# A change to a kernel

A Trainium2 kernel in Tile. Each change is traced through the code before it is run; then its result is given, and at the end why.

## The inputs

From the reference program:

~~~python
kernel_name = 'mk_cond_resid_d2_seqx_r2_08221c'
_drawn_inputs = setup_inputs
def setup_inputs(seed: int=0):
    np.random.seed(seed)
    _w = jnp.asarray
    def _rec_inputs():
        import jax
        import jax.numpy as jnp
        _rk = jax.random.key(seed)
        x = -0.0003929 + 0.9999 * jax.random.normal(jax.random.fold_in(_rk, 1), (4, 1024, 1024), jnp.float32)
        _lenS = 1024 - jax.random.randint(jax.random.fold_in(_rk, 7), (4,), 0, max(1, 1024 // 4) + 1, jnp.int32)
        _lenS2 = 1024 - jax.random.randint(jax.random.fold_in(_rk, 8), (4,), 0, max(1, 1024 // 4) + 1, jnp.int32)
        cond_2048 = 0.00782532 + 1.00527 * jax.random.normal(jax.random.fold_in(_rk, 11), (4, 1024), jnp.float32)
        return (x, cond_2048)
    x, cond_2048 = _rec_inputs()
    def _L0_cond_setup():
        import jax, jax.numpy as jnp
        import numpy as np
        HEADS = 16
        EPS = 1e-06
        def _rms_norm(x, g):
            xf = x.astype(jnp.float32)
            y = xf * jax.lax.rsqrt(jnp.mean(xf * xf, axis=-1, keepdims=True) + EPS)
            return y.astype(x.dtype) * g
        key = jax.random.key(seed)
        ks = jax.random.split(key, 6)
        b, n, dim, emb_dim = (4, 1024, 1024, 1024)
        d_head = dim // HEADS
        return {'x': jax.random.normal(ks[0], (b, n, dim), jnp.float32), 'emb': jax.random.normal(ks[1], (b, 1, emb_dim), jnp.float32), 'W_emb': jax.random.normal(ks[2], (emb_dim, 2 * dim), jnp.float32) * emb_dim ** (-0.5), 'b_emb': jnp.zeros((2 * dim,), jnp.float32), 'g_norm': jnp.ones((dim,), jnp.float32), 'W_qkv': jax.random.normal(ks[3], (dim, 3 * dim), jnp.float32) * dim ** (-0.5), 'g_q': jnp.ones((d_head,), jnp.float32), 'g_k': jnp.ones((d_head,), jnp.float32), 'W_out': jax.random.normal(ks[4], (dim, dim), jnp.float32) * dim ** (-0.5)}
    _L0_cond_all = _L0_cond_setup()
    _L0_cond_in = {k: v for k, v in _L0_cond_all.items() if k in ('W_emb', 'b_emb', 'g_norm', 'W_qkv', 'g_q', 'g_k', 'W_out')}
    del _L0_cond_all
    def _L1_cond_setup():
        import jax, jax.numpy as jnp
        import numpy as np
        key = jax.random.key(seed)
        k1, k2, k3 = jax.random.split(key, 3)
        B, L, D, K = (4, 2048, 1024, 4)
        x = jax.random.normal(k1, (B, L, D), dtype=jnp.float32)
        w = jax.random.normal(k2, (K, 1, D), dtype=jnp.float32) * 0.1
        b = jax.random.normal(k3, (D,), dtype=jnp.float32) * 0.1
        return {'x': x, 'w': w, 'b': b}
    _L1_cond_all = _L1_cond_setup()
    _L1_cond_in = {k: v for k, v in _L1_cond_all.items() if k in ('b',)}
    del _L1_cond_all
    return {'x': x, 'cond_2048': cond_2048, 'L0_cond_W_emb': _L0_cond_in['W_emb'], 'L0_cond_b_emb': _L0_cond_in['b_emb'], 'L0_cond_g_norm': _L0_cond_in['g_norm'], 'L0_cond_W_qkv': _L0_cond_in['W_qkv'], 'L0_cond_g_q': _L0_cond_in['g_q'], 'L0_cond_g_k': _L0_cond_in['g_k'], 'L0_cond_W_out': _L0_cond_in['W_out'], 'L1_cond_b': _L1_cond_in['b']}
def setup_inputs(seed=0):
    import zlib
    import numpy as np
    out = dict(_drawn_inputs(seed))
    spreads = {'L0_cond_b_emb': (0.0, 0.1),
     'L0_cond_g_norm': (1.0, 0.578),
     'L0_cond_g_q': (1.0, 0.6),
     'L0_cond_g_k': (1.0, 0.6)}
    factors = {}
    for name, (base, spread) in spreads.items():
        noise = np.random.default_rng([zlib.crc32(name.encode()), seed]).standard_normal(out[name].shape)
        drawn = base * np.exp(spread * noise) if base else spread * noise
        out[name] = jnp.asarray(drawn.astype(out[name].dtype))
    for name, factor in factors.items():
        out[name] = (out[name] * factor).astype(out[name].dtype)
    return out
~~~

## The kernel

This version passes the check below.

~~~python
import math
from contextlib import ExitStack
from itertools import accumulate
import concourse.bass as bass
import concourse.tile as tile
from concourse import bass_isa, mybir
from concourse.masks import make_identity
from concourse._compat import with_exitstack
F32 = mybir.dt.float32
AF = mybir.ActivationFunctionType
ALU = mybir.AluOpType
AX = mybir.AxisListType
P = 128
HEADS = 16
EPS = 1e-06
@with_exitstack
def kernel_body(
    ctx: ExitStack,
    tc: tile.TileContext,
    x: bass.AP,
    cond: bass.AP,
    w_emb: bass.AP,
    b_emb: bass.AP,
    g_norm: bass.AP,
    w_qkv: bass.AP,
    g_q: bass.AP,
    g_k: bass.AP,
    w_out: bass.AP,
    conv_b: bass.AP,
    out: bass.AP,
):
    nc = tc.nc
    B, N, DIM = x.shape
    D = DIM // HEADS
    NJ = DIM // P
    NT = N // P
    HN = N // 2
    HT = NT // 2
    TAPS = cond.shape[0]
    PAD = TAPS - 1
    W3 = 3 * P
    KH = NJ // 2
    assert 2 * D == P and HN == 512 and B == TAPS
    const = ctx.enter_context(tc.tile_pool(name="const", bufs=1))
    wpool = ctx.enter_context(tc.tile_pool(name="wpool", bufs=1))
    apool = ctx.enter_context(tc.tile_pool(name="apool", bufs=1))
    small = ctx.enter_context(tc.tile_pool(name="small", bufs=2))
    ps_s = ctx.enter_context(tc.tile_pool(name="ps_s", bufs=2, space=bass.MemoryType.PSUM))
    ps_m = ctx.enter_context(tc.tile_pool(name="ps_m", bufs=3, space=bass.MemoryType.PSUM))
    ps_a = ctx.enter_context(tc.tile_pool(name="ps_a", bufs=1, space=bass.MemoryType.PSUM))
    engines = {
        mybir.EngineType.PE,
        mybir.EngineType.DVE,
        mybir.EngineType.Activation,
        mybir.EngineType.Pool,
    }
    ctx.enter_context(tc.manual_schedule(engines=engines))
    pending = []
    def defer(n, key, step):
        pending.append([n, key, step])
    def tick():
        for entry in pending:
            entry[0] -= 1
        for entry in [e for e in pending if e[0] <= 0]:
            pending.remove(entry)
            entry[2]()
    def need(*key):
        for entry in [e for e in pending if e[1] == key]:
            pending.remove(entry)
            entry[2]()
    turn = [0]
    def evacuate(dst, src):
        turn[0] ^= 1
        if turn[0]:
            nc.scalar.copy(dst, src)
        else:
            nc.vector.tensor_copy(dst, src)
    ident = const.tile([P, P], F32, name="ident")
    make_identity(nc, ident)
    ones = const.tile([P, D], F32, name="ones")
    nc.vector.memset(ones, 1.0)
    R_COND, R_G, R_CB, R_BE = 0, TAPS * NJ, (TAPS + 1) * NJ, (TAPS + 2) * NJ
    R_GQ = R_BE + 2 * NJ
    NR = R_GQ + 2
    rows = apool.tile([P, HN], F32, tag="junk", name="rows", bufs=1)[:NR, :P]
    nc.sync.dma_start(rows[R_COND:R_G, :], cond.rearrange("k (j p) -> (k j) p", p=P))
    nc.sync.dma_start(rows[R_G:R_CB, :], g_norm.rearrange("(j p) -> j p", p=P))
    nc.sync.dma_start(rows[R_CB:R_BE, :], conv_b.rearrange("(j p) -> j p", p=P))
    nc.sync.dma_start(rows[R_BE:R_GQ, :], b_emb.rearrange("(j p) -> j p", p=P))
    for i, g in enumerate((g_q, g_k)):
        for h in range(2):
            nc.sync.dma_start(rows[R_GQ + i : R_GQ + i + 1, h * D : (h + 1) * D], g.rearrange("(o d) -> o d", o=1))
    cols_ps = ps_m.tile([P, 512], F32, tag="m", name="cols_ps")
    nc.tensor.transpose(cols_ps[:, :NR], rows, ident[:NR, :NR])
    cols = const.tile([P, NR], F32, name="cols")
    nc.vector.tensor_copy(cols, cols_ps[:, :NR])
    condT = apool.tile([P, HN], F32, tag="rec", name="condT", bufs=1)
    condT = condT[:, : NJ * B].rearrange("p (j b) -> p j b", b=B)
    nc.vector.tensor_copy(condT, cols[:, R_COND:R_G].rearrange("p (b j) -> p j b", j=NJ))
    gqk = const.tile([P, 1], F32, name="gqk")
    nc.vector.scalar_tensor_tensor(
        gqk,
        cols[:, R_GQ : R_GQ + 1],
        1.0 / math.sqrt(D),
        cols[:, R_GQ + 1 : R_GQ + 2],
        ALU.mult,
        ALU.mult,
    )
    tap_self = const.tile([P, NJ], F32, name="tap_self")
    nc.vector.tensor_scalar_add(tap_self, cols[:, R_COND + PAD * NJ : R_G], 1.0)
    halo = const.tile([P, NJ, PAD], F32, name="halo")
    mod_sb = []
    for g in range(2):
        mod_ps = ps_s.tile([P, 2, HN], F32, tag="s", name=f"mod_ps_{g}")
        for k in range(NJ):
            we = apool.tile([P, 2, HN], F32, tag="sp", name=f"we_{g}_{k}", bufs=9)
            nc.sync.dma_start(
                we, w_emb[k * P : (k + 1) * P, g * DIM : (g + 1) * DIM].rearrange("p (h d) -> p h d", h=2)
            )
            for h in range(2):
                nc.tensor.matmul(
                    mod_ps[:B, h, :], condT[:, k, :], we[:, h, :], start=(k == 0), stop=(k == NJ - 1)
                )
        mod_sb.append(apool.tile([P, DIM], F32, tag=("mx", "sum")[g], name=f"mod_sb_{g}", bufs=1))
        evacuate(mod_sb[g][:B, :], mod_ps[:B].rearrange("p h d -> p (h d)"))
    modT_ps = ps_m.tile([P, 512], F32, tag="m", name="modT_ps")[:, : 2 * NJ * B]
    for c in range(2 * NJ):
        nc.tensor.transpose(
            modT_ps[:, c * B : (c + 1) * B], mod_sb[c // NJ][:B, c % NJ * P : (c % NJ + 1) * P], ident[:B, :B]
        )
    mod = const.tile([P, 2 * NJ, B], F32, name="mod")
    nc.vector.tensor_add(
        mod,
        modT_ps.rearrange("p (c b) -> p c b", b=B),
        cols[:, R_BE:R_GQ].unsqueeze(2).to_broadcast([P, 2 * NJ, B]),
    )
    gain = mod[:, :NJ, :]
    nc.vector.scalar_tensor_tensor(
        gain,
        mod[:, :NJ, :],
        1.0,
        cols[:, R_G:R_CB].unsqueeze(2).to_broadcast([P, NJ, B]),
        ALU.add,
        ALU.mult,
    )
    class Quarter:
        def __init__(self, b, q):
            self.b, self.q = b, q
        def load(self):
            b, q = self.b, self.q
            self.xt = {}
            for i in range(2):
                t0 = (2 * q + i) * P
                for g in range(2):
                    xt = apool.tile([P, HN], F32, tag="xt", name=f"xt_{b}_{q}_{i}_{g}", bufs=4)
                    nc.sync.dma_start(xt, x[b, t0 : t0 + P, g * HN : (g + 1) * HN])
                    self.xt[i, g] = xt
            defer(2, ("x", b, q), self.squares)
            defer(3, ("x", b, q), self.root)
            defer(4, ("x", b, q), self.scale)
        def squares(self):
            b, q = self.b, self.q
            self.ss = small.tile([P, 2, 2], F32, tag="ss", name=f"ss_{b}_{q}")
            for i in range(2):
                for g in range(2):
                    sq = apool.tile([P, HN], F32, tag="junk", name=f"xsq_{b}_{q}_{i}_{g}", bufs=1)
                    nc.scalar.activation(sq, self.xt[i, g], AF.Square, accum_out=self.ss[:, i, g : g + 1])
        def root(self):
            self.rn = small.tile([P, 2], F32, tag="rn", name=f"rn_{self.b}_{self.q}")
            nc.vector.tensor_add(self.rn, self.ss[:, :, 0], self.ss[:, :, 1])
            nc.vector.tensor_scalar(self.rn, self.rn, 1.0 / DIM, EPS, ALU.mult, ALU.add)
            nc.scalar.activation(self.rn, self.rn, AF.Sqrt)
        def scale(self):
            nc.vector.reciprocal(self.rn, self.rn)
            for i in range(2):
                for g in range(2):
                    nc.vector.tensor_scalar_mul(self.xt[i, g], self.xt[i, g], self.rn[:, i : i + 1])
        def chunks(self, g):
            b, q = self.b, self.q
            need("x", b, q)
            if g == 0:
                self.xnT = apool.tile([P, NJ, 2 * P], F32, tag="xnT", name=f"xnT_{b}_{q}", bufs=4)
            tp = ps_m.tile([P, 2, 2 * P], F32, tag="m", name=f"xtp_{b}_{q}_{g}")
            for jj in range(2):
                j = 2 * g + jj
                for i in range(2):
                    nc.tensor.transpose(
                        tp[:, jj, i * P : (i + 1) * P],
                        self.xt[i, j // KH][:, j % KH * P : (j % KH + 1) * P],
                        ident,
                    )
            for jj in range(2):
                j = 2 * g + jj
                dst = self.xnT[:, j, :]
                s, t = gain[:, j, b : b + 1], mod[:, NJ + j, b : b + 1]
                if jj:
                    nc.scalar.activation(dst, tp[:, jj, :], AF.Identity, bias=t, scale=s)
                else:
                    nc.vector.tensor_scalar(dst, tp[:, jj, :], s, t, ALU.mult, ALU.add)
    class Pair:
        def __init__(self, b, c):
            self.b, self.c = b, c
            self.qk = {}
        def load(self):
            b, c = self.b, self.c
            self.w = []
            for kh in range(2):
                w = wpool.tile([P, KH, W3], F32, tag="w", name=f"w_{b}_{c}_{kh}", bufs=3)
                for s in range(3):
                    col = s * DIM + c * P
                    nc.sync.dma_start(
                        w[:, :, s * P : (s + 1) * P],
                        w_qkv[kh * HN : (kh + 1) * HN, col : col + P].rearrange("(k p) d -> p k d", p=P),
                    )
                self.w.append(w)
        def begin(self):
            b, c = self.b, self.c
            self.v = apool.tile([P, NT, P], F32, tag="v", name=f"v_{b}_{c}", bufs=3)
            self.qT, self.kT = {}, {}
        def project(self, t, kh):
            b, c = self.b, self.c
            if kh == 0:
                self.pm = ps_m.tile([P, 512], F32, tag="m", name=f"pqkv_{b}_{c}_{t}")
            pm = self.pm
            for k in range(kh * KH, (kh + 1) * KH):
                nc.tensor.matmul(
                    pm[:, :W3],
                    quarters[b, t // 2].xnT[:, k, t % 2 * P : (t % 2 + 1) * P],
                    self.w[k // KH][:, k % KH, :],
                    start=(k == 0),
                    stop=(k == NJ - 1),
                )
            if kh == 0:
                return
            g = t // HT
            if t % HT == 0:
                self.qk[g] = apool.tile([P, HT, 2 * P], F32, tag="qk", name=f"qk_{b}_{c}_{g}", bufs=2)
            nc.scalar.copy(self.qk[g][:, t % HT, :], pm[:, : 2 * P])
            nc.vector.tensor_copy(self.v[:, t, :], pm[:, 2 * P : W3])
            if t % HT == HT - 1:
                for n, step in ((1, self.squares), (2, self.sums), (3, self.root), (4, self.scale)):
                    defer(n, ("qk", b, c, g), lambda step=step: step(g))
        def squares(self, g):
            qk = self.qk[g].rearrange("p t (h d) -> p (t h) d", d=D)
            self.sq = []
            for i in range(2):
                sq = apool.tile([P, 2 * HT, D], F32, tag="x", name=f"sq_{self.b}_{self.c}_{g}_{i}", bufs=6)
                nc.scalar.activation(sq, qk[:, 2 * HT * i : 2 * HT * (i + 1), :], AF.Square)
                self.sq.append(sq)
        def sums(self, g):
            self.ms = small.tile([P, 4 * HT], F32, tag="ms", name=f"ms_{self.b}_{self.c}_{g}")
            for i in range(2):
                nc.vector.tensor_reduce(self.ms[:, 2 * HT * i : 2 * HT * (i + 1)], self.sq[i], AX.X, ALU.add)
            nc.vector.tensor_scalar(self.ms, self.ms, 1.0 / D, EPS, ALU.mult, ALU.add)
        def root(self, g):
            nc.scalar.activation(self.ms, self.ms, AF.Sqrt)
        def scale(self, g):
            qk = self.qk[g].rearrange("p t (h d) -> p (t h) d", d=D)
            nc.vector.reciprocal(self.ms, self.ms)
            nc.vector.tensor_mul(qk, qk, self.ms.unsqueeze(2).to_broadcast([P, 4 * HT, D]))
        def transposes(self, g, s):
            b, c = self.b, self.c
            need("qk", b, c, g)
            tp = ps_m.tile([P, HN], F32, tag="m", name=f"qkt_{b}_{c}_{g}_{s}")
            for i in range(HT):
                nc.tensor.transpose(
                    tp[:, i * P : (i + 1) * P], self.qk[g][:, i, s * P : (s + 1) * P], ident
                )
            tag = ("qT", "kT")[s]
            dst = apool.tile([P, HN], F32, tag=tag, name=f"{tag}_{b}_{c}_{g}", bufs=3)
            if s:
                nc.vector.tensor_scalar_mul(dst, tp, gqk)
            else:
                nc.scalar.copy(dst, tp)
            (self.qT, self.kT)[s][g] = dst
    class Unit:
        def __init__(self, pr, half):
            self.pr, self.half = pr, half
            self.name = f"{pr.b}_{pr.c}_{half}"
            self.sp = []
        def scores(self, kts):
            pr = self.pr
            for kt in kts:
                ps = ps_s.tile([P, 2, HN], F32, tag="s", name=f"s_{self.name}_{kt}")
                for h in range(2):
                    nc.tensor.matmul(
                        ps[:, h, :],
                        pr.kT[kt // HT][h * D : (h + 1) * D, kt % HT * P : (kt % HT + 1) * P],
                        pr.qT[self.half][h * D : (h + 1) * D, :],
                        start=True,
                        stop=True,
                    )
                sp = apool.tile([P, 2, HN], F32, tag="sp", name=f"sp_{self.name}_{kt}", bufs=9)
                nc.scalar.copy(sp, ps)
                self.sp.append(sp)
                if kt:
                    defer(1, ("mx", self.name), lambda kt=kt: self.running(kt))
        def running(self, kt):
            if kt == 1:
                self.mx = apool.tile([P, 2, HN], F32, tag="mx", name=f"mx_{self.name}", bufs=1)
            nc.vector.tensor_max(self.mx, self.mx if kt > 1 else self.sp[0], self.sp[kt])
        def maximum(self):
            need("mx", self.name)
            self.mb = apool.tile([P, 2, HN], F32, tag="mb", name=f"mb_{self.name}", bufs=1)
            nc.gpsimd.partition_all_reduce(
                self.mb.rearrange("p h q -> p (h q)"),
                self.mx.rearrange("p h q -> p (h q)"),
                P,
                bass_isa.ReduceOp.max,
            )
        def broadcast(self):
            mb = ps_s.tile([P, 2, HN], F32, tag="s", name=f"mbp_{self.name}")
            nc.scalar.copy(mb, self.mb)
            self.mb = mb
            self.sum = apool.tile([P, 2, HN], F32, tag="sum", name=f"sum_{self.name}", bufs=1)
        def softmax(self, kts):
            for kt in kts:
                sp = self.sp[kt]
                nc.vector.tensor_sub(sp, sp, self.mb)
                nc.scalar.activation(sp, sp, AF.Exp)
                if kt:
                    nc.gpsimd.tensor_tensor(self.sum, self.sum if kt > 1 else self.sp[0], sp, ALU.add)
        def values(self, kts):
            if kts[0] == 0:
                self.pav = ps_a.tile([P, HN], F32, tag="a", name=f"pav_{self.name}")
            for kt in kts:
                for h in range(2):
                    nc.tensor.matmul(
                        self.pav[h * D : (h + 1) * D, :],
                        self.pr.v[:, kt, h * D : (h + 1) * D],
                        self.sp[kt][:, h, :],
                        start=(kt == 0),
                        stop=(kt == NT - 1),
                    )
        def finish(self):
            b, c = self.pr.b, self.pr.c
            tot = ps_m.tile([P, HN], F32, tag="m", name=f"tot_{self.name}")
            for h in range(2):
                nc.tensor.matmul(
                    tot[h * D : (h + 1) * D, :], ones, self.sum[:, h, :], start=True, stop=True
                )
            rec = apool.tile([P, HN], F32, tag="rec", name=f"rec_{self.name}", bufs=1)
            nc.vector.reciprocal(rec, tot)
            oT = apool.tile([P, HN], F32, tag="oT", name=f"oT_{self.name}", bufs=22)
            nc.vector.tensor_mul(oT, self.pav, rec)
            oTs[b, c, self.half] = oT
    class Out:
        def __init__(self, b, j, half):
            self.b, self.j, self.half = b, j, half
            self.name = f"{b}_{j}_{half}"
        def load(self):
            b, j, half = self.b, self.j, self.half
            js = slice(j * P, (j + 1) * P)
            self.xc = apool.tile([P, HT, P], F32, tag="x", name=f"xc_{self.name}", bufs=6)
            nc.sync.dma_start(
                self.xc, x[b, half * HN : (half + 1) * HN, js].rearrange("(t p) d -> p t d", p=P)
            )
            self.w = []
            for kh in range(2):
                w = wpool.tile([P, KH, P], F32, tag="wo", name=f"wo_{self.name}_{kh}", bufs=3)
                nc.sync.dma_start(w, w_out[kh * HN : (kh + 1) * HN, js].rearrange("(k p) d -> p k d", p=P))
                self.w.append(w)
            defer(4, ("wo", self.name), self.diagonal)
        def diagonal(self):
            d = self.w[self.j // KH][:, self.j % KH, :]
            nc.vector.tensor_add(d, d, ident)
        def residual(self):
            xp = ps_m.tile([P, 512], F32, tag="m", name=f"xp_{self.name}")
            for i in range(HT):
                nc.tensor.transpose(xp[:, i * P : (i + 1) * P], self.xc[:, i, :], ident)
            self.x1 = apool.tile([P, PAD + HN], F32, tag="x1", name=f"x1_{self.name}", bufs=1)
            nc.scalar.copy(self.x1[:, PAD:], xp)
        def product(self, kh):
            b, j, half, x1 = self.b, self.j, self.half, self.x1
            need("wo", self.name)
            if kh == 0:
                self.pm = ps_m.tile([P, 512], F32, tag="m", name=f"po_{self.name}")
            for k in range(kh * KH, (kh + 1) * KH):
                nc.tensor.matmul(
                    self.pm,
                    self.w[kh][:, k % KH, :],
                    oTs[b, k, half],
                    start=(k == 0),
                    stop=(k == NJ - 1),
                )
            if kh == 0:
                return
            if half:
                nc.vector.tensor_copy(x1[:, :PAD], halo[:, j, :])
            else:
                nc.vector.memset(x1[:, :PAD], 0.0)
            nc.vector.tensor_add(x1[:, PAD:], x1[:, PAD:], self.pm)
            defer(1, ("y", self.name), self.last_tap)
            defer(2, ("y", self.name), self.taps)
        def last_tap(self):
            self.y = apool.tile([P, HN], F32, tag="x", name=f"y_{self.name}", bufs=6)
            nc.scalar.activation(
                self.y,
                self.x1[:, PAD:],
                AF.Identity,
                bias=cols[:, R_CB + self.j : R_CB + self.j + 1],
                scale=tap_self[:, self.j : self.j + 1],
            )
        def taps(self):
            for k in range(PAD - 1, -1, -1):
                r = R_COND + k * NJ + self.j
                nc.vector.scalar_tensor_tensor(
                    self.y, self.x1[:, k : k + HN], cols[:, r : r + 1], self.y, ALU.mult, ALU.add
                )
            if self.half == 0:
                nc.vector.tensor_copy(halo[:, self.j, :], self.x1[:, HN : HN + PAD])
        def store(self):
            b, j, half = self.b, self.j, self.half
            need("y", self.name)
            tp = ps_m.tile([P, 512], F32, tag="m", name=f"otp_{self.name}")
            for i in range(HT):
                nc.tensor.transpose(
                    tp[:, i * P : (i + 1) * P], self.y[:, i * P : (i + 1) * P], ident
                )
            ot = apool.tile([P, HT, P], F32, tag="x", name=f"ot_{self.name}", bufs=6)
            evacuate(ot.rearrange("p t d -> p (t d)"), tp)
            nc.gpsimd.dma_start(
                out[b, half * HN : (half + 1) * HN, j * P : (j + 1) * P].rearrange("(t p) d -> p t d", p=P), ot
            )
    SHARES = (0.06, 0.15, 0.06, 0.30, 0.43)
    LEAD = 3
    quarters, pairs, oTs, outs = {}, {}, {}, {}
    NB = 2 * NJ
    NTILES = B * NJ * NT
    def ahead(T):
        n, t = divmod(T, NT)
        b, c = divmod(n, NJ)
        pieces = []
        if t == 0:
            pairs[b, c] = Pair(b, c)
            pieces.append((0.0, pairs[b, c].load))
        if c == 0 and t % 2 == 0:
            quarters[b, t // 2] = Quarter(b, t // 2)
            pieces.append((0.0, quarters[b, t // 2].load))
        return pieces
    def tile(T):
        n, t = divmod(T, NT)
        b, c = divmod(n, NJ)
        pieces = []
        ends, te = divmod(T - LEAD, NT)
        if ends < 0 or te % HT != HT - 1:
            turns = {}
        else:
            pr = pairs[divmod(ends, NJ)]
            turns = {s: (0.45, lambda s=s: pr.transposes(te // HT, s)) for s in range(2)}
        if turns:
            pieces.append(turns[1])
        if T < NTILES:
            pr_ = pairs[b, c]
            if t == 0:
                pieces.append((0.0, pr_.begin))
            if c == 0 and t % 2 == 0:
                for g in range(4):
                    pieces.append((0.45, lambda g=g: quarters[b, t // 2].chunks(g)))
            pieces.append((2.6, lambda: pr_.project(t, 0)))
            if turns:
                pieces.append(turns[0])
            pieces.append((2.6, lambda: pr_.project(t, 1)))
        elif turns:
            pieces.append(turns[0])
        return pieces
    def out_load(m):
        if m < B * NB and m not in outs:
            b, i = divmod(m, NB)
            outs[m] = Out(b, i % NJ, i // NJ)
            outs[m].load()
    def out_pieces(m):
        return [
            (0.0, lambda: out_load(m)),
            (0.45, lambda: outs[m].residual()),
            (0.0, lambda: out_load(m + 1)),
            (3.5, lambda: outs[m].product(0)),
            (3.5, lambda: outs[m].product(1)),
        ]
    AHEAD = 2
    plan = [2, 1, 1, 1, 1, 1, 1, 1, 1, 1, 1, 1, 1, 1, 1, 0]
    last_plan = [2, 1, 1, 1, 1, 1, 1, 1, 1, 1, 0, 1, 0, 1, 2, 1]
    assert sum(plan) == NB and sum(last_plan) == NB and len(plan) == NB
    late = []
    def store():
        while late:
            late.pop(0)()
    def between(p):
        b, i = divmod(p, NB)
        slots = []
        for T in range(4 * p + NT + LEAD, 4 * p + NT + LEAD + 4):
            slots.append(tile(T) if T < NTILES + LEAD else [])
            if T + AHEAD < NTILES:
                slots[-1] += ahead(T + AHEAD)
        pl = last_plan if b == B - 1 else plan
        ks = range(sum(pl[:i]), sum(pl[: i + 1])) if b else ()
        slots[0].append((0.45, store))
        for a, k in enumerate(ks):
            m = (b - 1) * NB + k
            slots[a] += out_pieces(m)
            if a:
                slots[a].append((0.45, store))
            slots[a].append((0.0, lambda m=m: late.append(outs[m].store)))
        return [piece for slot in slots for piece in slot]
    def cut(pieces, shares):
        ends = list(accumulate(shares))
        total = sum(t for t, _ in pieces)
        stretches, done = [[] for _ in shares], 0.0
        for t, piece in pieces:
            at = (done + t / 2) / max(total, 1e-9) * ends[-1]
            stretches[next((i for i, e in enumerate(ends) if at < e), len(ends) - 1)].append((t, piece))
            done += t
        return stretches
    def run(pieces):
        for t, piece in pieces:
            piece()
            if t:
                tick()
    run(ahead(0))
    for T in range(NT + LEAD):
        run(tile(T))
        run(ahead(T + AHEAD))
    LAST = (B - 1) * NB
    own = []
    for m in range(LAST, LAST + NJ - 1):
        own += out_pieces(m) + [(0.45, store), (0.0, lambda m=m: late.append(outs[m].store))]
    last = None
    for p in range(B * NB):
        unit = Unit(pairs[divmod(p // 2, NJ)], p % 2)
        stretches = cut(between(p), SHARES)
        if p == B * NB - 1:
            stretches = cut(between(p), SHARES[:2]) + cut(own, SHARES[2:])
        stretches = iter(stretches)
        def fill():
            run(next(stretches))
        unit.scores((0, 1))
        tick()
        if last is not None:
            last.values(range(0, HT))
            tick()
        fill()
        unit.scores((2, 3))
        tick()
        fill()
        unit.scores((4, 5))
        tick()
        if last is not None:
            last.values(range(HT, NT))
            tick()
            last.finish()
            tick()
        fill()
        unit.scores((6, 7))
        unit.maximum()
        tick()
        fill()
        unit.broadcast()
        steps = [(0, 1), (2, 3), (4, 5), (6, 7)]
        unit.softmax(steps.pop(0))
        for t, piece in next(stretches):
            run([(t, piece)])
            if t >= 1.0 and steps:
                unit.softmax(steps.pop(0))
        for kts in steps:
            unit.softmax(kts)
        last = unit
    last.values(range(NT))
    tick()
    last.finish()
    tick()
    for m in range(LAST + NJ - 1, B * NB):
        run(out_pieces(m) + [(0.45, store)])
        late.append(outs[m].store)
    store()
_INS = [
    "x",
    "cond_2048",
    "L0_cond_W_emb",
    "L0_cond_b_emb",
    "L0_cond_g_norm",
    "L0_cond_W_qkv",
    "L0_cond_g_q",
    "L0_cond_g_k",
    "L0_cond_W_out",
    "L1_cond_b",
]
_OUTS = [((4, 1024, 1024), "float32")]
def kernel(**inputs):
    import numpy as _np
    import concourse.bacc as _bacc
    import concourse.tile as _tile
    from concourse import mybir as _mybir
    from concourse.bass_utils import run_bass_kernel_spmd as _run
    nc = _bacc.Bacc("TRN2", target_bir_lowering=False, num_devices=1)
    arrays, args = {}, []
    for name in _INS:
        a = _np.ascontiguousarray(inputs[name])
        arrays[f"in_{name}_dram"] = a
        args.append(nc.dram_tensor(f"in_{name}_dram", a.shape, _mybir.dt.from_np(a.dtype), kind="ExternalInput").ap())
    for i, (shape, dtype) in enumerate(_OUTS):
        dt = _mybir.dt.from_np(_np.dtype(dtype))
        args.append(nc.dram_tensor(f"out_{i}_dram", shape, dt, kind="ExternalOutput").ap())
    with _tile.TileContext(nc) as tc:
        kernel_body(tc, *args)
    r = _run(nc, [arrays], core_ids=[0])
    return r.results[0]["out_0_dram"]
~~~

## The check

Each version is built for the chip and then run in the instruction-level simulator with its race detector on. The run must end, and the outputs must be finite and agree with the reference within bounds. A version can fail by a data race, a semaphore race, a deadlock, NaN or inf, wrong values, a read of memory that it has not written, or a refusal by the build. The simulator fills memory that was never written with NaN and refuses most reads of bytes that still belong to an earlier tile. Tile gives a tile its slot at its first write; tiles of one tag take their slots in the order in which the code first writes them, while other ready work may be reordered; a deadlock over slots is found when the kernel is built.

## Change 1, to the kernel above

~~~diff
--- before.py
+++ after.py
@@ -1,6 +1,6 @@
 import math
 from contextlib import ExitStack
-from itertools import accumulate
+from itertools import accumulate, count
 import concourse.bass as bass
 import concourse.tile as tile
 from concourse import bass_isa, mybir
@@ -55,19 +55,24 @@
         mybir.EngineType.Pool,
     }
     ctx.enter_context(tc.manual_schedule(engines=engines))
+    clock = [0.0]
     pending = []
-    def defer(n, key, step):
-        pending.append([n, key, step])
-    def tick():
-        for entry in pending:
-            entry[0] -= 1
-        for entry in [e for e in pending if e[0] <= 0]:
+    serial = count()
+    def defer(delay, key, step):
+        pending.append((clock[0] + delay, next(serial), key, step))
+    def flush(due):
+        while True:
+            ready = [e for e in pending if due(e)]
+            if not ready:
+                return
+            entry = min(ready, key=lambda e: e[:2])
             pending.remove(entry)
-            entry[2]()
+            entry[3]()
+    def tick(us):
+        clock[0] += us
+        flush(lambda e: e[0] <= clock[0])
     def need(*key):
-        for entry in [e for e in pending if e[1] == key]:
-            pending.remove(entry)
-            entry[2]()
+        flush(lambda e: e[2] == key)
     turn = [0]
     def evacuate(dst, src):
         turn[0] ^= 1
@@ -79,10 +84,12 @@
     make_identity(nc, ident)
     ones = const.tile([P, D], F32, name="ones")
     nc.vector.memset(ones, 1.0)
+    eps = const.tile([P, 1], F32, name="eps")
+    nc.vector.memset(eps, EPS)
     R_COND, R_G, R_CB, R_BE = 0, TAPS * NJ, (TAPS + 1) * NJ, (TAPS + 2) * NJ
     R_GQ = R_BE + 2 * NJ
     NR = R_GQ + 2
-    rows = apool.tile([P, HN], F32, tag="junk", name="rows", bufs=1)[:NR, :P]
+    rows = apool.tile([P, HN], F32, tag="xs", name="rows", bufs=2)[:NR, :P]
     nc.sync.dma_start(rows[R_COND:R_G, :], cond.rearrange("k (j p) -> (k j) p", p=P))
     nc.sync.dma_start(rows[R_G:R_CB, :], g_norm.rearrange("(j p) -> j p", p=P))
     nc.sync.dma_start(rows[R_CB:R_BE, :], conv_b.rearrange("(j p) -> j p", p=P))
@@ -109,10 +116,84 @@
     tap_self = const.tile([P, NJ], F32, name="tap_self")
     nc.vector.tensor_scalar_add(tap_self, cols[:, R_COND + PAD * NJ : R_G], 1.0)
     halo = const.tile([P, NJ, PAD], F32, name="halo")
+    xnTs, oTs, rn, chunks = {}, {}, {}, {}
+    class Norm:
+        def __init__(self, b, tiles, parts=2):
+            self.b, self.tiles = b, tiles
+            n = len(tiles)
+            self.name = f"{b}_{tiles[0]}"
+            self.ss = small.tile([P, NT * 2], F32, tag="ss", name=f"ss_{self.name}", bufs=3)
+            self.ss = self.ss[:, : n * parts].rearrange("p (g i) -> p i g" if parts > 2 else "p (i g) -> p i g", i=n)
+            self.rn = small.tile([P, NT], F32, tag="rn", name=f"rn_{self.name}", bufs=3)[:, :n]
+        def squares(self, i):
+            t0 = self.tiles[i] * P
+            for g in range(2):
+                xs = apool.tile([P, HN], F32, tag="xs", name=f"xs_{self.name}_{i}_{g}", bufs=2)
+                nc.sync.dma_start(xs, x[self.b, t0 : t0 + P, g * HN : (g + 1) * HN])
+                defer(5.0 + g, ("x", self.name), lambda xs=xs, g=g: self.square(xs, i, g))
+        def square(self, xs, i, g):
+            nc.scalar.activation(xs, xs, AF.Square, accum_out=self.ss[:, i, g : g + 1])
+        def squares_of(self, chunk):
+            for i in range(2):
+                xs = apool.tile([P, HN], F32, tag="xs", name=f"xs_{chunk.name}_{i}", bufs=2)
+                at = self.ss[:, i, chunk.g : chunk.g + 1]
+                nc.scalar.activation(xs[:, : 2 * P], chunk.x[:, i, :], AF.Square, accum_out=at)
+        def root(self):
+            need("x", self.name)
+            nc.vector.tensor_reduce(self.rn, self.ss, AX.X, ALU.add)
+            nc.scalar.activation(self.rn, self.rn, AF.Sqrt, bias=eps, scale=1.0 / DIM)
+            nc.vector.reciprocal(self.rn, self.rn)
+            for i, t in enumerate(self.tiles):
+                rn[self.b, t] = self.rn[:, i : i + 1]
+    class Chunk:
+        def __init__(self, s):
+            self.b, q = divmod(s // 4, 4)
+            self.q, self.g = q, s % 4
+            self.name = f"{self.b}_{q}_{self.g}"
+        def load(self):
+            q, g = self.q, self.g
+            self.x = apool.tile([P, 2, 2 * P], F32, tag="xg", name=f"xg_{self.name}", bufs=4)
+            nc.sync.dma_start(
+                self.x,
+                x[self.b, 2 * q * P : 2 * (q + 1) * P, 2 * g * P : 2 * (g + 1) * P].rearrange(
+                    "(i p) d -> p i d", p=P
+                ),
+            )
+            if self.name[:3] != "0_0":
+                defer(6.5, ("xg", self.name), self.scale)
+        def scale(self):
+            for i in range(2):
+                xi = self.x[:, i, :]
+                nc.scalar.activation(xi, xi, AF.Identity, scale=rn[self.b, 2 * self.q + i])
+        def transposes(self):
+            b, q, g = self.b, self.q, self.g
+            need("xg", self.name)
+            if g == 0:
+                xnTs[b, q] = apool.tile([P, NJ, 2 * P], F32, tag="xnT", name=f"xnT_{b}_{q}", bufs=4)
+            tp = ps_m.tile([P, 2, 2 * P], F32, tag="m", name=f"xtp_{self.name}")
+            for jj in range(2):
+                for i in range(2):
+                    nc.tensor.transpose(
+                        tp[:, jj, i * P : (i + 1) * P], self.x[:, i, jj * P : (jj + 1) * P], ident
+                    )
+            for jj in range(2):
+                j = 2 * g + jj
+                dst = xnTs[b, q][:, j, :]
+                s, t = gain[:, j, b : b + 1], mod[:, NJ + j, b : b + 1]
+                nc.scalar.activation(dst, tp[:, jj, :], AF.Identity, bias=t, scale=s)
     mod_sb = []
     for g in range(2):
         mod_ps = ps_s.tile([P, 2, HN], F32, tag="s", name=f"mod_ps_{g}")
         for k in range(NJ):
+            if (g, k) == (1, 0):
+                first = Norm(0, (0, 1), parts=4)
+                for s in range(4):
+                    chunks[s] = Chunk(s)
+                    chunks[s].load()
+                    first.squares_of(chunks[s])
+                first.root()
+                for s in range(4):
+                    chunks[s].scale()
             we = apool.tile([P, 2, HN], F32, tag="sp", name=f"we_{g}_{k}", bufs=9)
             nc.sync.dma_start(
                 we, w_emb[k * P : (k + 1) * P, g * DIM : (g + 1) * DIM].rearrange("p (h d) -> p h d", h=2)
@@ -143,60 +224,6 @@
         ALU.add,
         ALU.mult,
     )
-    class Quarter:
-        def __init__(self, b, q):
-            self.b, self.q = b, q
-        def load(self):
-            b, q = self.b, self.q
-            self.xt = {}
-            for i in range(2):
-                t0 = (2 * q + i) * P
-                for g in range(2):
-                    xt = apool.tile([P, HN], F32, tag="xt", name=f"xt_{b}_{q}_{i}_{g}", bufs=4)
-                    nc.sync.dma_start(xt, x[b, t0 : t0 + P, g * HN : (g + 1) * HN])
-                    self.xt[i, g] = xt
-            defer(2, ("x", b, q), self.squares)
-            defer(3, ("x", b, q), self.root)
-            defer(4, ("x", b, q), self.scale)
-        def squares(self):
-            b, q = self.b, self.q
-            self.ss = small.tile([P, 2, 2], F32, tag="ss", name=f"ss_{b}_{q}")
-            for i in range(2):
-                for g in range(2):
-                    sq = apool.tile([P, HN], F32, tag="junk", name=f"xsq_{b}_{q}_{i}_{g}", bufs=1)
-                    nc.scalar.activation(sq, self.xt[i, g], AF.Square, accum_out=self.ss[:, i, g : g + 1])
-        def root(self):
-            self.rn = small.tile([P, 2], F32, tag="rn", name=f"rn_{self.b}_{self.q}")
-            nc.vector.tensor_add(self.rn, self.ss[:, :, 0], self.ss[:, :, 1])
-            nc.vector.tensor_scalar(self.rn, self.rn, 1.0 / DIM, EPS, ALU.mult, ALU.add)
-            nc.scalar.activation(self.rn, self.rn, AF.Sqrt)
-        def scale(self):
-            nc.vector.reciprocal(self.rn, self.rn)
-            for i in range(2):
-                for g in range(2):
-                    nc.vector.tensor_scalar_mul(self.xt[i, g], self.xt[i, g], self.rn[:, i : i + 1])
-        def chunks(self, g):
-            b, q = self.b, self.q
-            need("x", b, q)
-            if g == 0:
-                self.xnT = apool.tile([P, NJ, 2 * P], F32, tag="xnT", name=f"xnT_{b}_{q}", bufs=4)
-            tp = ps_m.tile([P, 2, 2 * P], F32, tag="m", name=f"xtp_{b}_{q}_{g}")
-            for jj in range(2):
-                j = 2 * g + jj
-                for i in range(2):
-                    nc.tensor.transpose(
-                        tp[:, jj, i * P : (i + 1) * P],
-                        self.xt[i, j // KH][:, j % KH * P : (j % KH + 1) * P],
-                        ident,
-                    )
-            for jj in range(2):
-                j = 2 * g + jj
-                dst = self.xnT[:, j, :]
-                s, t = gain[:, j, b : b + 1], mod[:, NJ + j, b : b + 1]
-                if jj:
-                    nc.scalar.activation(dst, tp[:, jj, :], AF.Identity, bias=t, scale=s)
-                else:
-                    nc.vector.tensor_scalar(dst, tp[:, jj, :], s, t, ALU.mult, ALU.add)
     class Pair:
         def __init__(self, b, c):
             self.b, self.c = b, c
@@ -225,7 +252,7 @@
             for k in range(kh * KH, (kh + 1) * KH):
                 nc.tensor.matmul(
                     pm[:, :W3],
-                    quarters[b, t // 2].xnT[:, k, t % 2 * P : (t % 2 + 1) * P],
+                    xnTs[b, t // 2][:, k, t % 2 * P : (t % 2 + 1) * P],
                     self.w[k // KH][:, k % KH, :],
                     start=(k == 0),
                     stop=(k == NJ - 1),
@@ -236,10 +263,11 @@
             if t % HT == 0:
                 self.qk[g] = apool.tile([P, HT, 2 * P], F32, tag="qk", name=f"qk_{b}_{c}_{g}", bufs=2)
             nc.scalar.copy(self.qk[g][:, t % HT, :], pm[:, : 2 * P])
-            nc.vector.tensor_copy(self.v[:, t, :], pm[:, 2 * P : W3])
+            nc.scalar.copy(self.v[:, t, :], pm[:, 2 * P : W3])
             if t % HT == HT - 1:
-                for n, step in ((1, self.squares), (2, self.sums), (3, self.root), (4, self.scale)):
-                    defer(n, ("qk", b, c, g), lambda step=step: step(g))
+                steps = ((0.6, self.squares), (2.2, self.sums), (4.2, self.root), (6.2, self.scale))
+                for delay, step in steps:
+                    defer(delay, ("qk", b, c, g), lambda step=step: step(g))
         def squares(self, g):
             qk = self.qk[g].rearrange("p t (h d) -> p (t h) d", d=D)
             self.sq = []
@@ -251,9 +279,8 @@
             self.ms = small.tile([P, 4 * HT], F32, tag="ms", name=f"ms_{self.b}_{self.c}_{g}")
             for i in range(2):
                 nc.vector.tensor_reduce(self.ms[:, 2 * HT * i : 2 * HT * (i + 1)], self.sq[i], AX.X, ALU.add)
-            nc.vector.tensor_scalar(self.ms, self.ms, 1.0 / D, EPS, ALU.mult, ALU.add)
         def root(self, g):
-            nc.scalar.activation(self.ms, self.ms, AF.Sqrt)
+            nc.scalar.activation(self.ms, self.ms, AF.Sqrt, bias=eps, scale=1.0 / D)
         def scale(self, g):
             qk = self.qk[g].rearrange("p t (h d) -> p (t h) d", d=D)
             nc.vector.reciprocal(self.ms, self.ms)
@@ -269,7 +296,7 @@
             tag = ("qT", "kT")[s]
             dst = apool.tile([P, HN], F32, tag=tag, name=f"{tag}_{b}_{c}_{g}", bufs=3)
             if s:
-                nc.vector.tensor_scalar_mul(dst, tp, gqk)
+                nc.scalar.activation(dst, tp, AF.Identity, scale=gqk)
             else:
                 nc.scalar.copy(dst, tp)
             (self.qT, self.kT)[s][g] = dst
@@ -294,14 +321,14 @@
                 nc.scalar.copy(sp, ps)
                 self.sp.append(sp)
                 if kt:
-                    defer(1, ("mx", self.name), lambda kt=kt: self.running(kt))
+                    defer(1.2, ("mx", self.name), lambda kt=kt: self.running(kt))
+                tick(PAIR)
         def running(self, kt):
             if kt == 1:
                 self.mx = apool.tile([P, 2, HN], F32, tag="mx", name=f"mx_{self.name}", bufs=1)
             nc.vector.tensor_max(self.mx, self.mx if kt > 1 else self.sp[0], self.sp[kt])
         def maximum(self):
-            need("mx", self.name)
-            self.mb = apool.tile([P, 2, HN], F32, tag="mb", name=f"mb_{self.name}", bufs=1)
+            self.mb = apool.tile([P, 2, HN], F32, tag="sum", name=f"mb_{self.name}", bufs=1)
             nc.gpsimd.partition_all_reduce(
                 self.mb.rearrange("p h q -> p (h q)"),
                 self.mx.rearrange("p h q -> p (h q)"),
@@ -313,13 +340,21 @@
             nc.scalar.copy(mb, self.mb)
             self.mb = mb
             self.sum = apool.tile([P, 2, HN], F32, tag="sum", name=f"sum_{self.name}", bufs=1)
-        def softmax(self, kts):
-            for kt in kts:
-                sp = self.sp[kt]
-                nc.vector.tensor_sub(sp, sp, self.mb)
-                nc.scalar.activation(sp, sp, AF.Exp)
-                if kt:
-                    nc.gpsimd.tensor_tensor(self.sum, self.sum if kt > 1 else self.sp[0], sp, ALU.add)
+        def shift(self, kt):
+            nc.vector.tensor_sub(self.sp[kt], self.sp[kt], self.mb)
+        def weigh(self, kt):
+            sp = self.sp[kt]
+            nc.scalar.activation(sp, sp, AF.Exp)
+            if kt:
+                nc.gpsimd.tensor_tensor(self.sum, self.sum if kt > 1 else self.sp[0], sp, ALU.add)
+        def softmax(self):
+            key = ("exp", self.name)
+            defer(TO_MAX, key, self.maximum)
+            defer(TO_SPREAD, key, self.broadcast)
+            for kt in range(NT):
+                at = TO_SHIFT + kt * STEP
+                defer(at, key, lambda kt=kt: self.shift(kt))
+                defer(at + TO_EXP, key, lambda kt=kt: self.weigh(kt))
         def values(self, kts):
             if kts[0] == 0:
                 self.pav = ps_a.tile([P, HN], F32, tag="a", name=f"pav_{self.name}")
@@ -332,6 +367,7 @@
                         start=(kt == 0),
                         stop=(kt == NT - 1),
                     )
+                tick(PAIR)
         def finish(self):
             b, c = self.pr.b, self.pr.c
             tot = ps_m.tile([P, HN], F32, tag="m", name=f"tot_{self.name}")
@@ -339,6 +375,10 @@
                 nc.tensor.matmul(
                     tot[h * D : (h + 1) * D, :], ones, self.sum[:, h, :], start=True, stop=True
                 )
+            tick(2 * PAIR)
+            defer(0.1, ("oT", b, c, self.half), lambda: self.divide(tot))
+        def divide(self, tot):
+            b, c = self.pr.b, self.pr.c
             rec = apool.tile([P, HN], F32, tag="rec", name=f"rec_{self.name}", bufs=1)
             nc.vector.reciprocal(rec, tot)
             oT = apool.tile([P, HN], F32, tag="oT", name=f"oT_{self.name}", bufs=22)
@@ -360,10 +400,10 @@
                 w = wpool.tile([P, KH, P], F32, tag="wo", name=f"wo_{self.name}_{kh}", bufs=3)
                 nc.sync.dma_start(w, w_out[kh * HN : (kh + 1) * HN, js].rearrange("(k p) d -> p k d", p=P))
                 self.w.append(w)
-            defer(4, ("wo", self.name), self.diagonal)
+            defer(4.5 if j < KH else 8.0, ("wo", self.name), self.diagonal)
         def diagonal(self):
             d = self.w[self.j // KH][:, self.j % KH, :]
-            nc.vector.tensor_add(d, d, ident)
+            (nc.vector if self.b == B - 1 else nc.gpsimd).tensor_tensor(d, d, ident, ALU.add)
         def residual(self):
             xp = ps_m.tile([P, 512], F32, tag="m", name=f"xp_{self.name}")
             for i in range(HT):
@@ -373,6 +413,8 @@
         def product(self, kh):
             b, j, half, x1 = self.b, self.j, self.half, self.x1
             need("wo", self.name)
+            for k in range(NJ):
+                need("oT", b, k, half)
             if kh == 0:
                 self.pm = ps_m.tile([P, 512], F32, tag="m", name=f"po_{self.name}")
             for k in range(kh * KH, (kh + 1) * KH):
@@ -390,8 +432,8 @@
             else:
                 nc.vector.memset(x1[:, :PAD], 0.0)
             nc.vector.tensor_add(x1[:, PAD:], x1[:, PAD:], self.pm)
-            defer(1, ("y", self.name), self.last_tap)
-            defer(2, ("y", self.name), self.taps)
+            defer(1.2, ("y", self.name), self.last_tap)
+            defer(2.4, ("y", self.name), self.taps)
         def last_tap(self):
             self.y = apool.tile([P, HN], F32, tag="x", name=f"y_{self.name}", bufs=6)
             nc.scalar.activation(
@@ -419,12 +461,15 @@
                 )
             ot = apool.tile([P, HT, P], F32, tag="x", name=f"ot_{self.name}", bufs=6)
             evacuate(ot.rearrange("p t d -> p (t d)"), tp)
-            nc.gpsimd.dma_start(
+            nc.sync.dma_start(
                 out[b, half * HN : (half + 1) * HN, j * P : (j + 1) * P].rearrange("(t p) d -> p t d", p=P), ot
             )
-    SHARES = (0.06, 0.15, 0.06, 0.30, 0.43)
+    PAIR = 0.9
+    TO_MAX, TO_SPREAD, TO_SHIFT, TO_EXP, STEP = 2.6, 6.5, 7.6, 1.3, 1.55
+    BEHIND = 20.0
+    SHARES = (0.25, 0.5, 0.25)
     LEAD = 3
-    quarters, pairs, oTs, outs = {}, {}, {}, {}
+    pairs, outs, norms = {}, {}, {}
     NB = 2 * NJ
     NTILES = B * NJ * NT
     def ahead(T):
@@ -434,10 +479,23 @@
         if t == 0:
             pairs[b, c] = Pair(b, c)
             pieces.append((0.0, pairs[b, c].load))
-        if c == 0 and t % 2 == 0:
-            quarters[b, t // 2] = Quarter(b, t // 2)
-            pieces.append((0.0, quarters[b, t // 2].load))
+        if c == NJ - 1 and b + 1 < B and t in (3, 4):
+            for g in range(2):
+                pieces.append((0.0, lambda g=g: chunk_load(16 * (b + 1) + (t - 3) * 2 + g)))
+        if c == NJ - 2 and b + 1 < B:
+            if t == 0:
+                norms[b + 1, 0] = Norm(b + 1, range(NT))
+            pieces.append((0.0, lambda: norms[b + 1, 0].squares(t)))
+        if c == NJ - 1 and b + 1 < B and t == 1:
+            pieces.append((0.0, norms[b + 1, 0].root))
         return pieces
+    def chunk_load(s):
+        if s < 16 * B:
+            chunks[s] = Chunk(s)
+            chunks[s].load()
+    def chunk(s):
+        early = [] if s % 16 >= 12 and s // 16 < B else [(0.0, lambda: chunk_load(s + 4))]
+        return [(0.45, lambda: chunks[s].transposes())] + early
     def tile(T):
         n, t = divmod(T, NT)
         b, c = divmod(n, NJ)
@@ -454,13 +512,16 @@
             pr_ = pairs[b, c]
             if t == 0:
                 pieces.append((0.0, pr_.begin))
-            if c == 0 and t % 2 == 0:
-                for g in range(4):
-                    pieces.append((0.45, lambda g=g: quarters[b, t // 2].chunks(g)))
-            pieces.append((2.6, lambda: pr_.project(t, 0)))
-            if turns:
-                pieces.append(turns[0])
-            pieces.append((2.6, lambda: pr_.project(t, 1)))
+            s = 4 * (4 * (b + 1 if c else b) + (t // 2 + 1 if c == 0 else 0)) + t % 2 * 2
+            norm = c == 0 and t < NT - 2 or c == NJ - 1 and t >= NT - 2 and b + 1 < B
+            for kh in range(2):
+                if norm and n:
+                    pieces += chunk(s + kh)
+                elif norm and t % 2:
+                    pieces += chunk(s - 2 + 2 * kh) + chunk(s - 1 + 2 * kh)
+                pieces.append((2.6, lambda kh=kh: pr_.project(t, kh)))
+                if turns and kh == 0:
+                    pieces.append(turns[0])
         elif turns:
             pieces.append(turns[0])
         return pieces
@@ -479,7 +540,7 @@
         ]
     AHEAD = 2
     plan = [2, 1, 1, 1, 1, 1, 1, 1, 1, 1, 1, 1, 1, 1, 1, 0]
-    last_plan = [2, 1, 1, 1, 1, 1, 1, 1, 1, 1, 0, 1, 0, 1, 2, 1]
+    last_plan = [2, 1, 1, 1, 1, 1, 1, 0, 1, 0, 1, 0, 1, 2, 3, 0]
     assert sum(plan) == NB and sum(last_plan) == NB and len(plan) == NB
     late = []
     def store():
@@ -514,10 +575,27 @@
     def run(pieces):
         for t, piece in pieces:
             piece()
-            if t:
-                tick()
+            tick(t)
+    def split(pieces):
+        left, n = BEHIND, len(pieces)
+        while n and left > 0:
+            n -= 1
+            left -= pieces[n][0]
+        return cut(pieces[:n], SHARES) + [pieces[n:]]
     run(ahead(0))
+    for q in range(1, NT // 2):
+        norms[q] = Norm(0, (2 * q, 2 * q + 1))
+    for i in range(2):
+        norms[1].squares(i)
+    for s in range(4):
+        run(chunk(s))
+    norms[1].root()
     for T in range(NT + LEAD):
+        if T in (0, 2):
+            for i in range(2):
+                norms[T // 2 + 2].squares(i)
+        if T in (1, 3):
+            norms[T // 2 + 2].root()
         run(tile(T))
         run(ahead(T + AHEAD))
     LAST = (B - 1) * NB
@@ -527,47 +605,32 @@
     last = None
     for p in range(B * NB):
         unit = Unit(pairs[divmod(p // 2, NJ)], p % 2)
-        stretches = cut(between(p), SHARES)
+        stretches = split(between(p))
         if p == B * NB - 1:
-            stretches = cut(between(p), SHARES[:2]) + cut(own, SHARES[2:])
+            stretches = cut(between(p), SHARES) + [own]
         stretches = iter(stretches)
         def fill():
             run(next(stretches))
         unit.scores((0, 1))
-        tick()
         if last is not None:
+            need("exp", last.name)
             last.values(range(0, HT))
-            tick()
         fill()
         unit.scores((2, 3))
-        tick()
         fill()
         unit.scores((4, 5))
-        tick()
         if last is not None:
             last.values(range(HT, NT))
-            tick()
             last.finish()
-            tick()
         fill()
         unit.scores((6, 7))
-        unit.maximum()
-        tick()
+        need("mx", unit.name)
+        unit.softmax()
         fill()
-        unit.broadcast()
-        steps = [(0, 1), (2, 3), (4, 5), (6, 7)]
-        unit.softmax(steps.pop(0))
-        for t, piece in next(stretches):
-            run([(t, piece)])
-            if t >= 1.0 and steps:
-                unit.softmax(steps.pop(0))
-        for kts in steps:
-            unit.softmax(kts)
         last = unit
+    need("exp", last.name)
     last.values(range(NT))
-    tick()
     last.finish()
-    tick()
     for m in range(LAST + NJ - 1, B * NB):
         run(out_pieces(m) + [(0.45, store)])
         late.append(outs[m].store)
~~~

### Trace

1. Hunks in order.
- `defer/tick/need` become a clock queue sorted by due time and serial.
- `eps` is a new const tile. `rows` moves from tag "junk" to "xs" (bufs 2).
- `Norm` and `Chunk` replace `Quarter`: tags ss, rn (bufs 3), xs (2), xg (4), xnT (4).
- The first four chunks load and normalise at `(g, k) == (1, 0)`.
- The v copy and the kT copy move to ScalarE. `Sqrt` takes `bias=eps`.
- `mb` moves to tag "sum" (bufs 1). Softmax becomes deferred `maximum`, `broadcast`, `shift` and `weigh`.
- `finish` defers `divide`. `diagonal` goes to GpSimd, except in the last batch. Output stores move to `nc.sync`.
- `ahead`, `tile`, `last_plan`, `split` and the main loop are rearranged.

2. Queue. `flush` takes the smallest (due, serial) repeatedly, and `tick(0)` runs only what is due. No deferred function calls `need` or `tick`, so nothing re-enters. `product(1)` defers taps at 1.2 and 2.4, then its piece ticks 3.5, so both run before the next `residual` writes `x1` (bufs 1). `project(t,1)` ticks 2.6, which covers `squares` (0.6) and `sums` (2.2); `need("qk",...)` would force any of the rest still pending.

3. Is every `rn` entry set before `scale` reads it? Chunks 0-3 are scaled explicitly after `first.root()`. The prologue loads chunks 4-7 with scale due 6.5 later; only 1.8 of clock passes before `norms[1].root()`. Chunks 8-11 load inside tile(1), after `norms[2].root()`; 12-15 load inside tile(3), after `norms[3].root()`. For batch b+1, `root` comes at c=7, t=1, and the first loads at t=3,4. All eight squares were issued over c=6, and `need("x", self.name)` would flush any still pending. Every read has its writer.

4. Chunk indices. For b=0, odd t: t=1 gives s=6, so chunks 4,5 then 6,7; t=3 gives 8-11; t=5 gives 12-15. `project(2)` reads xnT quarter 1 after t=1. For b≥1, c=7 at t=6,7 of the previous batch makes quarter 0, and c=0 at t=0..5 makes quarters 1-3. Quarter 0 of b+1 needs an xnT slot: the old quarter 0 was last read at c=7, t=1. Loads of s+4 follow the transposes of s, so xg has a free slot, and `s % 16 >= 12` stops the chain.

5. Norm shapes. For `first`, ss is [P,16][:, :8], seen as p i g with i=2, g=4; all eight columns get an `accum_out`. The others fill n·2 columns. `tensor_reduce` over X gives [P,n], matching `rn`. `Sqrt(ss/DIM + eps)` equals the old arithmetic. The Trainium skill's ScalarE page allows scale and bias as [128,1] pointers, so `scale=gqk`, `scale=rn[...]` and `bias=eps` are legal.

6. "sum" with one slot: can `mb` or `self.sum` clash? Order of first writes: mod_sb_1, mb of unit 0, sum of unit 0, mb of unit 1. `mb` is last read by the copy in `broadcast` (due 6.5); `sum` is first written by `weigh(1)` (due 7.6+1.55+1.3). The previous sum is read by `last.finish()`, issued before `unit.softmax()`. The Python rebinding `self.mb = mb` precedes every `shift`. Each release is already issued when the next writer comes.

7. Does the deferred softmax outlive its unit? The last `weigh` is due at 7.6+10.85+1.3 = 19.75. `split` keeps at least 20 of pieces for the last stretch if they exist. First: p=0 has tiles 11..14, 4×5.2+0.9+0.45 = 22.15. Middle: a last_plan zero, such as i=7, gives the same 22.15. Late: p=61 has tile 255 (5.2), two outs (14.9), stores 0.9 and turns 0.9: 21.9. p=62 has three outs, 22.35 plus stores. p=63 runs seven outs. So all steps are issued before the next `scores`, and the PSUM `mbp` (tag "s", bufs 2) holds no slot with a reader yet to be issued.

8. "sp" has nine slots. Unit p+1's kt=1 copy waits for last.sp[0], released by `values` kt=0, issued later on PE. That PE instruction sits behind the kt=1 score matmul, which needs only a score bank, and reads an Exp already issued. ScalarE waits and PE does not depend on it: no cycle. kt=5 against values(4) is the same.

9. ps_m (three slots) with `tot` held until `divide`. A cut may leave one `pm` open; then `tot` and one transpose tile make three, and that piece's tick of at least 0.45 exceeds 0.1, issuing `divide`. Tile pieces and out pieces are not interleaved, so two `pm` are not open together. ps_a is freed by `divide` before the next `values`.

10. oT, 22 slots, with the new last_plan sums 2,3,4,5,6,7,8,8,9,9,10,10,11,13,16,16. Out m=7 runs at i=6: 16 old + 6 new = 22. Out m=15 runs at i=14: 8 + 14 = 22. Unit 14's tile comes at i=15, when the old ones are gone. `need("oT", ...)` ensures the dictionary entry exists.

11. kT and qT, three slots: the fourth is written in the last slot of between(2c+1), in the tail stretch after `scores((6, 7))`. Its occupant is already read.

12. Could sync DMAs block in a ring? In c=6, `squares(t+1)` comes about 5.2 later while the earlier g=1 square is due at 6.0, so one xs load waits on a square still to be issued. Anything ScalarE does before that square would have to need a sync load queued behind. Outs are preloaded by `out_load(m + 1)`, weights two tiles ahead, and chunks start loading only at c=7. In the prologue, ScalarE needs only chunks 0-3 before `root` flushes the squares. No ring appears. Stores follow `product(m,0)`, whose release frees the waiting "wo" load ahead of them.

13. "x", six slots: xc(m), xc(m+1), y(m-1), y(m) and two sq is a full set, but readers of xc(m) and sq are issued early, so `ot` gets a slot.

14. `diagonal` on GpSimd reads and writes SBUF only. It lands before `product` through `need("wo", ...)`. For j≥KH its half waits on product(m,0), issued earlier (3.5+3.5 < 8). SBUF falls by 14 KiB (xt, junk, mb) and gains about 12 KiB (xg, xs).

15. Weighing: no printed line yields an unwritten read, a changed value or a closed wait ring. The riskiest access is the shared "sum" slot with deferred softmax; the order `last.finish()` before `unit.softmax()` and the 20 held back by `BEHIND` close it. The residual risk is a slot deadlock over xs loads on the sync queue. The forecast is a pass.

Verdict before the run: it passes the check (chance of passing: 85 in 100).

### Result

The version passed the check.

## Why change 1 passed

A near version read memory that it had not written, or went out of bounds:

~~~text
RuntimeError: Attempt to read data for sbuf tensor rn_0_4_245 (id: 53) accessed memory that's uninitialized
~~~

From that version to this one:

~~~diff
--- before.py
+++ after.py
@@ -126,6 +126,4 @@
             self.ss = self.ss[:, : n * parts].rearrange("p (g i) -> p i g" if parts > 2 else "p (i g) -> p i g", i=n)
             self.rn = small.tile([P, NT], F32, tag="rn", name=f"rn_{self.name}", bufs=3)[:, :n]
-            for i, t in enumerate(tiles):
-                rn[b, t] = self, self.rn[:, i : i + 1]
         def squares(self, i):
             t0 = self.tiles[i] * P
@@ -146,4 +144,6 @@
             nc.scalar.activation(self.rn, self.rn, AF.Sqrt, bias=eps, scale=1.0 / DIM)
             nc.vector.reciprocal(self.rn, self.rn)
+            for i, t in enumerate(self.tiles):
+                rn[self.b, t] = self.rn[:, i : i + 1]
     class Chunk:
         def __init__(self, s):
@@ -165,5 +165,5 @@
             for i in range(2):
                 xi = self.x[:, i, :]
-                nc.scalar.activation(xi, xi, AF.Identity, scale=rn[self.b, 2 * self.q + i][1])
+                nc.scalar.activation(xi, xi, AF.Identity, scale=rn[self.b, 2 * self.q + i])
         def transposes(self):
             b, q, g = self.b, self.q, self.g
@@ -592,10 +592,10 @@
     norms[1].root()
     for T in range(NT + LEAD):
-        q = T // 2 + 2
-        if q < NT // 2:
-            norms[q].squares(T % 2)
+        if T in (0, 2):
+            for i in range(2):
+                norms[T // 2 + 2].squares(i)
+        if T in (1, 3):
+            norms[T // 2 + 2].root()
         run(tile(T))
-        if q < NT // 2 and T % 2:
-            norms[q].root()
         run(ahead(T + AHEAD))
     LAST = (B - 1) * NB
~~~

The delicate place is the per-token factor `rn` in the prologue. In `tile(1)`, `transposes` of chunk 4 ticks 0.45, then `chunk_load(8)` defers chunk 8's `scale` by 6.5, so it is due 6.95 after the tile starts. That tile's pieces tick 4 × 0.45 + 2 × 2.6 = 7.0, so `scale` is written inside `tile(1)`, on its last tick. It reads tiles 4 and 5, which `norms[2]` produces.

This version calls `norms[T // 2 + 2].root()` at T = 1 before `run(tile(T))`. `root` first flushes the deferred squares with `need("x", self.name)`, then writes `rn`.

The near version ran `norms[q].root()` after `run(tile(T))`, with q = 2 at T = 1, and filled the dictionary in the constructor, so the lookup succeeded on an unwritten tile. The message names `rn_0_4`, the tile of `Norm(0, (4, 5))`, and does not name the reading instruction. Outside `root`, only `Chunk.scale` reads that tile, and chunk 8's `scale` is the only such read written before that `root`: chunk 9's falls due at 7.4, after `tile(1)` has ended.

The rule comes from the code: a consumer must be written after its producer, since Tile orders a read only behind earlier writes. Filling `rn` inside `root` would also turn such a slip into a missing key while the kernel is traced.

On a chip. No chip run of this version is shown, and a pass in the simulator leaves that open.

The trace in hindsight. The forecast was right. Step 3 decided it: "Chunks 8-11 load inside tile(1), after `norms[2].root()`" is the order the near version lacked, though the step did not work out that chunk 8 falls due at 6.95 of 7.0. Recounted and holding: 19.75 for the last `weigh`, 22.15 and 21.9 for the tails, 22 slots of oT, and 14 KiB freed against about 12 KiB added. Step 12 rested partly on "No ring appears" and step 13 on readers being "issued early"; neither was counted in full. The result settles the slot-deadlock doubt for the build and the simulator. Step 15 ranked the "sum" slot as riskiest, while the near run shows that the place of `root` was the narrower margin.

To carry over. When work is deferred on a modelled clock, add up the ticks between the deferral and the line that writes its operand, and check that the producer is issued first. A handle registered in a constructor proves nothing about its bytes.
